# A change to a kernel

A Trainium2 kernel in raw Bass. Each change is traced through the code before it is run; then its result is given, and at the end why.

## The inputs

From the reference program:

~~~python
kernel_name = 'mk_macaron_d2_jaxref_r8_201f1c'
~~~

The reference program's inputs, by name, type and shape:

~~~text
L0_attn_hidden_states: float32 [4, 512, 256]
L0_attn_Wq: float32 [256, 1024]
L0_attn_Wk: float32 [256, 1024]
L0_attn_Wv: float32 [256, 256]
L0_attn_Wg: float32 [256, 256]
L0_attn_Wgk0: float32 [256, 16]
L0_attn_Wgk1: float32 [16, 1024]
L0_attn_bgk1: float32 [1024]
L0_attn_g_norm_w: float32 [32]
L0_attn_Wo: float32 [256, 256]
L0_ffn_gate_weight: float32 [64, 256]
L0_ffn_Wg: float32 [64, 176, 256]
L0_ffn_Wu: float32 [64, 176, 256]
L0_ffn_Wd: float32 [64, 256, 176]
L0_ffn_Sg: float32 [352, 256]
L0_ffn_Su: float32 [352, 256]
L0_ffn_Sd: float32 [256, 352]
L1_attn_W_q: float32 [256, 2048]
L1_attn_W_kv_down: float32 [256, 64]
L1_attn_W_kv_up: float32 [64, 2048]
L1_attn_W_o: float32 [2048, 256]
L1_ffn_Wr: float32 [256, 8]
L1_ffn_We: float32 [8, 256, 256]
L1_ffn_be: float32 [8, 256]
~~~

## The kernel

This version passes the check below. Parts that the changes do not touch are left out, as marked.

~~~python
from contextlib import ExitStack
import concourse.bass as bass
from concourse import mybir
ALU = mybir.AluOpType
ACT = mybir.ActivationFunctionType
AX = mybir.AxisListType.X
F32 = mybir.dt.float32
BF16 = mybir.dt.bfloat16
U32 = mybir.dt.uint32
F32R = mybir.dt.float32r
FP16 = mybir.dt.float16
P = 128
TILE = 32
B, T, D = 4, 512, 256
N = B * T
NT = N // P
TB = T // P
# ... lines 18 to 30 left out
NSUB = T // SUB
E1 = 8
H1, DH, LAT = 16, 128, 64
PAIRS = H1 // 2
# ... lines 35 to 37 left out
        self.eng, self.sem, self.before, self.per, self.n = eng, sem, step * per, per, 0
# ... lines 39 to 51 left out
    def sb(self, name, shape, dt=F32):
        return self.ctx.enter_context(self.nc.sbuf_tensor("sb_" + name, shape, dt))
    def sem(self, name):
        if name not in self.sems:
            if self.cleared:
                self.sems[name] = self.cleared.pop()
            else:
                self.sems[name] = self.ctx.enter_context(self.nc.semaphore(name))
        return self.sems[name]
# ... lines 61 to 66 left out
    def sb(name, shape, dt=F32):
        return ctx.enter_context(nc.sbuf_tensor("sb_" + name, shape, dt))
# ... lines 69 to 80 left out
def load_and_prepare(nc, k, w):
    loaded_ffn = k.sem("w0_ffn_loaded")
    made = k.sem("constants_made")
    with ExitStack() as ctx:
        block = ctx.enter_context(nc.Block())
        @block.sync
        def _(sp):
# ... lines 88 to 93 left out
            for c, (m0, m) in enumerate(MSC):
# ... lines 95 to 136 left out
    for at in range(0, 3 * LRS, LRS):
# ... lines 138 to 148 left out
def dense_experts(nc, k, r, store=None, combine=None):
    stats_done, rstd_ready = k.sem("d_stats_steps"), k.sem("d_rstd_ready")
    xn_ready, xT_raw, xT_ready = k.sem("d_xn_ready"), k.sem("d_xT_psum_ready"), k.sem("d_xT_ready")
    high_ready, low_ready = k.sem("d_xT_high_ready"), k.sem("d_xT_low_ready")
# ... lines 153 to 158 left out
    NP = E1 // 2
    with ExitStack() as ctx:
        sb, ps = scoped(nc, ctx)
# ... lines 162 to 182 left out
        if combine is not None:
# ... lines 184 to 188 left out
        ps_e = [ps(f"d{r}_ps_e{j}", [P, 2, D]) for j in range(NP)]
# ... lines 190 to 199 left out
        def _(pe):
            pe.wait_ge(k.sem("w1_loaded"), 16 * 3)
            def transposed(n, u):
# ... lines 203 to 205 left out
                pe.wait_ge(high_ready, g + 1)
# ... lines 207 to 215 left out
            def pair(n, u, j):
                g = n + r * NT
                pe.wait_ge(pair_free, g * NP + (j + 1))
# ... lines 219 to 225 left out
            def tile(n, u):
                g = n + r * NT
                pe.wait_ge(high_ready, g + 2)
                pe.wait_ge(low_ready, g + 1)
                pair(n, u, 0)
                if live(n + 1):
                    transposed(n + 1, 1 - u)
                pair(n, u, 1)
# ... lines 234 to 237 left out
                pair(n, u, 2)
# ... lines 239 to 241 left out
                pair(n, u, 3)
# ... lines 243 to 247 left out
        def _(act):
            def copies(n, u):
                g = n + r * NT
                act.wait_ge(xT_raw, g + 1)
                act.activation(xT[u][:, :, :], ps_x[:, :, :], ACT.Copy).then_inc(xT_ready, 1)
                act.activation(xTs[u][0][:, :, :], ps_x[:, :, :], ACT.Copy).then_inc(high_ready, 1)
# ... lines 254 to 265 left out
            def tile(n, u):
# ... lines 267 to 270 left out
                act.activation(gateT[:, :], ps_g[:, :], ACT.Copy).then_inc(gateT_ready, 1)
# ... lines 272 to 277 left out
            for c in range(DC):
                act.activation(we[0][:, c, :, :], k.we1[:, c, :, :], ACT.Copy).then_inc(we_high, 1)
# ... lines 280 to 285 left out
        if combine is not None:
# ... lines 287 to 291 left out
        def _(dve):
            if r == 0:
                dve.sem_inc(pair_free, NP)
                for sem in (xT_ready, high_ready, out_ready):
# ... lines 296 to 300 left out
            def statistics(n, u):
                g = n + r * NT
                x = k.X[:, n, :]
                if combine is not None:
# ... lines 305 to 311 left out
            def add(n, u, *which):
                if combine is not None and live(n):
                    for j in which:
                        add_row(dve, k, combine, n, u, rows, j)
            def normalise(n, u):
                g = n + r * NT
                dve.wait_ge(rstd_ready, g + 1)
                dve.tensor_scalar(xn[u][:, :], k.X[:, n, :], mv[u][:, 0:1], rstd[u][:, 0:1],
                                  ALU.subtract, ALU.mult).then_inc(xn_ready, 1)
            def leaders(n, u):
                g = n + r * NT
                s = Steps(dve, k.sem("d_leader_steps"), g, 3)
                dve.wait_ge(high_ready, g + 2)
                dve.tensor_tensor(xTs[u][1][:, :, :], xT[u][:, :, :], xTs[u][0][:, :, :].bitcast(F32),
                                  ALU.subtract).then_inc(low_ready, 1)
# ... lines 327 to 331 left out
                dve.tensor_tensor(gap[:, :], top[:, 1:2], top[:, 0:1], ALU.subtract).then_inc(gap_ready, 1)
# ... lines 333 to 356 left out
            def weigh_even(n, u, j):
                g = n + r * NT
                x = k.X[:, n, :]
                dve.wait_ge(pair_ready, g * NP + (j + 1))
                if j:
                    dve.wait_ge(even_added, g * NP + j)
                dve.scalar_tensor_tensor(out=x, in0=ps_e[j][:, 0, :], scalar=gate[u][:, 2 * j:2 * j + 1], in1=x,
                                         op0=ALU.mult, op1=ALU.add).then_inc(even_added, 1)
            def weigh_odd(n, u, j):
# ... lines 366 to 369 left out
                else:
                    dve.wait_ge(pair_free, g * NP + (NP + j))
# ... lines 372 to 374 left out
            def tile(n, u):
# ... lines 376 to 394 left out
                def add_up():
                    dve.wait_ge(k.sem("d_even_steps"), g * NP + NP)
                    dve.wait_ge(pair_free, g * NP + 2 * NP)
# ... lines 398 to 415 left out
            for c in range(DC):
                dve.wait_ge(we_high, r * DC + c + 1)
                dve.tensor_tensor(we[1][:, c, :, :], k.we1[:, c, :, :], we[0][:, c, :, :].bitcast(F32),
                                  ALU.subtract).then_inc(we_low, 1)
# ... lines 420 to 424 left out
        if store is not None:
# ... lines 426 to 431 left out
def route(nc, k, r):
# ... lines 433 to 449 left out
    with ExitStack() as ctx:
        sb, ps = scoped(nc, ctx)
# ... lines 452 to 526 left out
        def _(pe):
# ... lines 528 to 581 left out
            def down(q, half):
                if half == 0:
                    pe.wait_ge(hid_ready, 2 * (q0 + q + 1))
                if down_bank(q, half) is ps_d and (q0 + q or half):
                    pe.wait_ge(down_used, 2 * (q0 + q) + half)
                for tile in (2 * half, 2 * half + 1):
                    for c, (m0, rows) in enumerate(MSC):
# ... lines 589 to 626 left out
        def _(act):
            def xnT_copy(m):
                act.wait_ge(xT_raw, g0 + m + 1)
                act.activation(xnT[:, :, 2 * m * P:2 * (m + 1) * P].rearrange("p c (i t) -> p i c t", t=P),
                               ps_x[:, :].rearrange("p (i c t) -> p i c t", i=2, c=DC), ACT.Copy).then_inc(xnT_ready, 1)
# ... lines 632 to 652 left out
            def tokens(m):
# ... lines 654 to 657 left out
                for i in range(2):
                    n = 2 * m + i
                    ins = act.activation(hot_tok[m % 2][:, i, :, :], hot[m % 2][:, i, :, :], ACT.Copy,
                                         scale=k.token0[:, n:n + 1])
                ins.then_inc(tokens_ready, 1)
            def gate_up_copies(q, c):
# ... lines 664 to 667 left out
                act.activation(sgate[q % 2][0:rows, c, :], ps_s[0][0:rows, :], ACT.Copy)
                act.activation(sup[q % 2][0:rows, c, :], ps_s[1][0:rows, :], ACT.Copy).then_inc(gu_copied, 1)
# ... lines 670 to 705 left out
        def _(pool):
# ... lines 707 to 720 left out
            def places(m):
# ... lines 722 to 726 left out
                n_off = s.mark(pool.tensor_tensor(off[:, :, :], slots,
                                                  last_axis(posf[m % 2][:, :, :].rearrange("p i j -> p (i j)"), CAP),
                                                  ALU.subtract))
# ... lines 730 to 935 left out
def routed_experts(nc, k, r):
# ... lines 937 to 944 left out
    with ExitStack() as ctx:
        sb, ps = scoped(nc, ctx)
# ... lines 947 to 1025 left out
        def _(act):
            def step(s, u, lap):
                g = s + r * E0
                if live(s, 0):
# ... lines 1030 to 1033 left out
                    act.activation(xT[v][:, :, :], ps_x[v][:, :, :], ACT.Copy).then_inc(xT_ready, 1)
# ... lines 1035 to 1040 left out
                if live(s, 3):
# ... lines 1042 to 1045 left out
                    act.activation(y[v][:, :], ps_y[v][:, :], ACT.Copy).then_inc(y_ready, 1)
# ... lines 1047 to 1089 left out
def linear_attention(nc, k):
    A = 4
    HG = H0 // 2
# ... lines 1093 to 1098 left out
    xn_ready, low_ready, low_split = k.sem("g_xn_ready"), k.sem("g_low_ready"), k.sem("g_low_split")
# ... lines 1100 to 1115 left out
    with ExitStack() as ctx:
        sb, ps = scoped(nc, ctx)
        xn = [sb(f"g_xn{j}", [P, D]) for j in range(TB)]
        xT = [sb(f"g_xT{u}", [P, DC, T]) for u in range(2)]
        low = [sb(f"g_low{u}", [P, T], F32R) for u in range(2)]
        wgk1 = sb("g_wgk", [P, H0 * DK], F32R)
        minus_b = sb("g_minus_b", [P, H0])
        zm = sb("g_zm", [P, 2, HG, T])
        za = sb("g_za", [P, 2, HG, T])
        qp = sb("g_qp", [P, 2, HG, T])
        kp = sb("g_kp", [P, 2, HG, T])
# ... lines 1127 to 1130 left out
        sig = sb("g_sig", [P, T])
        g = sb("g_g", [P, T])
        v = [sb(f"g_v{u}", [P, TB, VH]) for u in range(2)]
        gw = [sb(f"g_gw{u}", [P, T]) for u in range(2)]
# ... lines 1135 to 1146 left out
        sq = sb("g_sq", [P, T])
        ln_ms = sb("g_ln_ms", [P, T])
        rms = sb("g_rms", [P, T])
        on = sb("g_on", [P, 2, T])
# ... lines 1151 to 1153 left out
        ps_o = [ps(f"g_ps_o{u}", [P, T]) for u in range(2)]
# ... lines 1155 to 1185 left out
        def _(pe):
# ... lines 1187 to 1207 left out
            def gate(u, h):
                if u >= U:
                    return
                hh = u % 2 * HG + h
                pe.wait_ge(low_split, batch_of(u) + 1)
                to = take("z", u, h)
                given(pe.matmul(to[:, :], wgk1[:, hh * DK:(hh + 1) * DK], low[batch_of(u) % 2][:, :], start=True, stop=True),
# ... lines 1215 to 1231 left out
            def projected(u, i):
# ... lines 1233 to 1235 left out
                hh = u % 2 * HG + i % HG
                to, x = take("qk", u, i), xT[batch_of(u) % 2]
                for c in range(DC):
                    ins = pe.matmul(to[:, :], weights[:, c, hh * DK:(hh + 1) * DK], x[:, c, :],
# ... lines 1240 to 1293 left out
            def output(b, j):
                if b is None:
# ... lines 1296 to 1301 left out
            def fold(n):
# ... lines 1303 to 1310 left out
                else:
                    for pair in range(2):
                        for hh in range(2):
                            h = 4 * (n - ABSORBS) + 2 * pair + hh
                            ins = pe.matmul(to[hh * LAT:(hh + 1) * LAT, pair * D:(pair + 1) * D], upT[:, h, :],
                                            wo1[:, h, :], start=True, stop=True)
                ins.then_inc(fold_ready, 1)
            def slot(u):
# ... lines 1319 to 1355 left out
                if b_in is not None:
# ... lines 1357 to 1367 left out
                if b_in is not None:
# ... lines 1369 to 1384 left out
        def _(act):
# ... lines 1386 to 1394 left out
            def xT_copies(b):
                for j in range(TB):
                    src = use(act, "tr", b, j)
                    act.activation(xT[b % 2][:, :, tokens(j)], src[:, 0:D].rearrange("p (c t) -> p c t", c=DC),
                                   ACT.Copy).then_inc(freed("tr", b, j), 1)
            def low_copy(b):
                src = use(act, "low", b)
                act.activation(low[b % 2][:, :], src[:, :], ACT.Copy).then_inc(low_ready, 1)
            def gate_parts(u):
                for h in range(HG):
                    hh = u % 2 * HG + h
                    src = use(act, "z", u, h)
                    act.activation(za[:, u % 2, h, :], src[:, :], ACT.Abs, bias=k.bgk1[:, hh:hh + 1]).then_inc(abs_ready, 1)
                    act.activation(zm[:, u % 2, h, :], src[:, :], ACT.Relu, scale=-1.0, bias=minus_b[:, hh:hh + 1])\
# ... lines 1409 to 1426 left out
            def value_copy(u):
                src = use(act, "v", u)
                act.activation(v[u % 2][:, :, :].rearrange("p j n -> p (j n)"), src[:, :], ACT.Copy)\
                   .then_inc(freed("v", u), 1)
            def gate_copies(u):
# ... lines 1432 to 1435 left out
                act.activation(g[:, :], src[:, :], ACT.Copy).then_inc(freed("g", u), 1)
# ... lines 1437 to 1441 left out
            def kT_copy(u, j):
                src = use(act, "kt", u, j)
                act.activation(kT[:, :, :], src[:, :].rearrange("p (h d) -> p h d", h=HG), ACT.Copy)\
                   .then_inc(freed("kt", u, j), 1)
            def kvT_copy(u, j):
                src = use(act, "kv", u, j)
                act.activation(kvT[:, :], src[:, 0:DK], ACT.Copy).then_inc(freed("kv", u, j), 1)
# ... lines 1449 to 1456 left out
            def fold_copy(n):
                act.wait_ge(fold_ready, n + 1)
                src = ps_fold[n % 2]
                if n < ABSORBS:
                    c, h0 = n % DC, n // DC * 8
                    act.activation(k.absorb[:, c, h0 * LAT:(h0 + 8) * LAT], src, ACT.Copy,
                                   scale=DH ** -0.5).then_inc(fold_free, 1)
                else:
                    at = 2 * (n - ABSORBS)
                    act.activation(k.mix[:, at:at + 2, :], src.rearrange("p (a d) -> p a d", d=D),
                                   ACT.Copy).then_inc(fold_free, 1)
            def slot(u):
                r, zs, qs, b_in = 0 <= u < U, u + 2 < U, 0 <= u + 1 < U, loaded_batch(u)
                if b_in is not None:
# ... lines 1471 to 1493 left out
                if b_in is not None:
# ... lines 1495 to 1499 left out
                if b_in is not None:
# ... lines 1501 to 1503 left out
            act.activation(wgk1[:, :], k.wgk1[:, :], ACT.Copy).then_inc(w_high, 1)
            act.activation(k.wo0[:, :, :], k.wo0[:, :, :], ACT.Copy, scale=k.gnorm[:, 0:1]).then_inc(w_high, 1)
# ... lines 1506 to 1538 left out
        def _(dve):
# ... lines 1540 to 1551 left out
            def normalise(b):
                dve.wait_ge(rstd_ready, b + 1)
                for j in range(TB):
                    dve.tensor_scalar(xn[j][:, :], k.X[:, b * TB + j, :], mv[b % 2][:, j, 0:1], rstd[:, j:j + 1],
                                      ALU.subtract, ALU.mult).then_inc(xn_ready, 1)
            def low_parts(b):
# ... lines 1558 to 1560 left out
                dve.tensor_tensor(to[rest, :], src[rest, :], to[rest, :].bitcast(F32), ALU.subtract).then_inc(low_split, 1)
# ... lines 1562 to 1571 left out
            def edges(u):
# ... lines 1573 to 1580 left out
                dve.tensor_tensor(spans[:, 0, :, :], mid[:, :, :], ends[:, :, 0:NSUB], ALU.subtract)
                dve.tensor_tensor(spans[:, 1, :, :], ends[:, :, 1:], ends[:, :, 0:NSUB], ALU.subtract)
                dve.tensor_tensor(spans[:, 2, :, :], ends[:, :, 1:], mid[:, :, :], ALU.subtract).then_inc(edge_ready, 1)
                for h in range(HG):
                    ins = dve.tensor_tensor(za[:, u % 2, h, :].rearrange("p (c s) -> p c s", s=SUB),
                                            zm[:, u % 2, h, :].rearrange("p (c s) -> p c s", s=SUB),
                                            over(mid[:, h, :], SUB), ALU.subtract)
# ... lines 1588 to 1632 left out
            def add_out(b, j):
                if b is None:
# ... lines 1635 to 1637 left out
            def slot(u):
                r, b_in, b_out = 0 <= u < U, loaded_batch(u), output_batch(u)
                n = 2 * u + 10
                kept = s.n
                if u == -2:
                    add_rows(4, range(TOPK))
                    statistics(4)
                    add_rows(5, range(TOPK))
                    statistics(5)
                if r:
                    masked(u, 0)
                for i in range(3):
                    scale(u + 1, i)
                if b_in is not None:
                    normalise(b_in)
                if r:
                    kept = state_added(u, 0, kept)
                add_rows(n, range(4))
                if r:
                    masked(u, 1)
                    kept = state_used(u, 1, kept)
                gate_sums(u + 2, range(1))
                scale(u + 1, 3)
                if u >= 1:
                    normed(u - 1)
                gate_sums(u + 2, range(1, 2))
                scale(u + 1, 4)
                if r:
                    kept = state_added(u, 1, kept)
                add_rows(n, range(4, 6))
                statistics(n)
                if r:
                    masked(u, 2)
                    kept = state_used(u, 2, kept)
                add_out(b_out, 0)
                add_out(b_out, 1)
                gate_sums(u + 2, range(2, 3))
                scale(u + 1, 5)
                gate_sums(u + 2, range(3, 4))
                edges(u + 2)
                scale(u + 1, 6)
                if r:
                    kept = state_added(u, 2, kept)
                add_rows(n + 1, range(3))
                add_out(b_out, 2)
                add_out(b_out, 3)
                if r:
                    masked(u, 3)
                    kept = state_used(u, 3, kept)
                scale(u + 1, 7)
                add_rows(n + 1, range(3, 6))
                statistics(n + 1)
                if b_in is not None:
                    low_parts(b_in)
            dve.memset(ends[:, :, 0:1], 0.0)
            dve.wait_ge(k.sem("w0_loaded"), W0)
            s.mark(dve.tensor_scalar(minus_b[:, :], k.bgk1[:, :], -1.0, None, ALU.mult))
            dve.wait_ge(w_high, 1)
            dve.tensor_tensor(wgk1[LRS:2 * LRS, :], k.wgk1[LRS:2 * LRS, :], wgk1[LRS:2 * LRS, :].bitcast(F32),
                              ALU.subtract).then_inc(w_low, 1)
            for n in range(TB):
                add_rows(n, range(TOPK))
                statistics(n)
            normalise(0)
            low_parts(0)
            for u in range(-2, U):
                slot(u)
            normed(U - 1)
            for j in range(TB):
                add_out(B - 1, j)
def latent_attention(nc, k):
    PER = PAIRS * TB
    NS = B * PER
    NP = B * PAIRS
    TLAG, VLAG = 2, 7
    KB = T // TILE
    NR, RPB = NS // 2, PER // 2
    RING, OSLOTS = 3, PAIRS + 4
    Q_AT = {1: 2, 2: 3, 3: 4, 6: 5, 7: 6, 12: 7, 13: PAIRS, 15: PAIRS + 1}
    MIX_AT = {4: (0, 0), 5: (0, 1), 8: (1, 0), 9: (1, 1)}
    TR_AT = {10: 0, 11: 1}
    LATT_AT, LATK_AT = 14, 0
# ... lines 1720 to 1726 stand in the diff
    lat_copied, lat_spread = k.sem("m_lat_copied"), k.sem("m_lat_spread")
    v_ready, o_copied = k.sem("m_values_ready"), k.sem("m_o_copied")
    def misc_of(d):
        b, e = d // RPB, d % RPB
        if e == LATK_AT and b > 0:
            return ("lat", b)
        if e in Q_AT and b * PAIRS + Q_AT[e] < NP:
            return ("q", b * PAIRS + Q_AT[e])
        if e in MIX_AT and b > 0:
            return ("mix", b - 1, MIX_AT[e][0])
        if e in TR_AT and b + 1 < B:
            return ("tr", b + 1, TR_AT[e])
        if e == LATT_AT and b + 1 < B:
            return ("latT", b + 1)
        return None
    uses = [("tr", 0, 0), ("tr", 0, 1), ("latT", 0), ("q", 0), ("q", 1), ("lat", 0)]
    for d in range(NR):
        if misc_of(d) is not None and misc_of(d) not in uses:
            uses.append(misc_of(d))
    uses += [("mix", B - 1, half) for half in range(2)]
# ... lines 1747 to 1753 stand in the diff
        mv = sb("m_mv", [P, 2, TB, 2])
        ln_var = sb("m_ln_var", [P, TB])
        rstd = sb("m_rstd", [P, TB])
        xn = [sb(f"m_xn{j}", [P, D]) for j in range(TB)]
        xT = [sb(f"m_xT{u}", [P, DC, T]) for u in range(2)]
        latT = [[sb(f"m_latT_{part}{u}", [P, T], F32R) for part in ("high", "low")] for u in range(2)]
# ... lines 1760 to 1765 stand in the diff
        prob = [sb(f"m_prob{u}", [P, 2, T]) for u in range(4)]
        pT = [sb(f"m_pT{u}", [P, 2, TB, KB, TILE]) for u in range(2)]
        oT = [sb(f"m_oT{u}", [P, T]) for u in range(OSLOTS)]
        ps_s = [ctx.enter_context(nc.psum_tensor(f"m_ps_s{u}", [P, 2, T], F32)) for u in range(2)]
        ps_v = ctx.enter_context(nc.psum_tensor("m_ps_v", [P, TB, T], F32))
        block = ctx.enter_context(nc.Block())
        def bank_of(key):
            return ps_v[:, use_at[key] % 2, :]
        def evicted(eng, key):
            eng.wait_ge(bank_free[use_at[key] % 2], use_at[key] // 2 + 1)
        def misc_at(s):
            return s // TB * 2 + s % TB - 1 if s % TB in (1, 2) and s < NS else None
        def last_use(s):
            done = [misc_of(misc_at(x)) for x in range(s) if misc_at(x) is not None]
            done = [use_at[key] for key in done if key is not None]
            return max(done, default=5)
        def rows_of(hh):
            return slice(hh * LAT, (hh + 1) * LAT)
        @block.tensor
        def _(pe):
            pe.wait_ge(k.sem("w1_loaded"), 16 * 3)
            def take(key):
                if use_at[key] >= 2:
                    pe.wait_ge(bank_free[use_at[key] % 2], use_at[key] // 2)
                return bank_of(key)
            def transposed(b, half):
                bank = take(("tr", b, half))
                for j in (2 * half, 2 * half + 1):
                    pe.wait_ge(xn_ready, b * TB + j + 1)
                    for c in range(DC):
                        at = ((j - 2 * half) * DC + c) * P
                        ins = pe.transpose(bank[:, at:at + P], xn[j][:, c * P:(c + 1) * P], k.ident[:, :])
                ins.then_inc(bank_full, 1)
            def latent_columns(b):
                bank = take(("latT", b))
                evicted(pe, ("tr", b, 0))
                evicted(pe, ("tr", b, 1))
                for c in range(DC):
                    ins = pe.matmul(bank[:, :], k.wkv1[:, c, :], xT[b % 2][:, c, :], start=(c == 0), stop=(c == DC - 1))
                ins.then_inc(bank_full, 1)
            def latent_rows(b):
                bank = take(("lat", b))
                for j in range(TB):
                    for c in range(DC):
                        ins = pe.matmul(bank[:, j * LAT:(j + 1) * LAT], xT[b % 2][:, c, j * P:(j + 1) * P],
                                        k.wkv1[:, c, 0:LAT], start=(c == 0), stop=(c == DC - 1))
                ins.then_inc(bank_full, 1)
            def queries(pair):
                b, p = pair // PAIRS, pair % PAIRS
                bank = take(("q", pair))
                evicted(pe, ("tr", b, 0))
                evicted(pe, ("tr", b, 1))
                for c in range(DC):
                    ins = pe.matmul(bank[:, :], k.absorb[:, c, p * P:(p + 1) * P], xT[b % 2][:, c, :],
                                    start=(c == 0), stop=(c == DC - 1))
                ins.then_inc(bank_full, 1)
            def mixed(b, t, to):
                pe.wait_ge(o_copied, (b + 1) * PAIRS)
                for p in range(PAIRS):
                    ins = pe.matmul(to, oT[(b * PAIRS + p) % OSLOTS][:, t * P:(t + 1) * P], k.mix[:, p, :],
                                    start=(p == 0), stop=(p == PAIRS - 1))
                return ins
            def scores(s):
# ... lines 1829 to 1835 stand in the diff
                cols = slice(t * P, (t + 1) * P)
                for hh in range(2):
                    pe.matmul(to[:, hh, :], q[:, hh, cols], latT[b % 2][0][:, :], start=True, stop=False)
                    ins = pe.matmul(to[:, hh, :], q[:, hh, cols], latT[b % 2][1][:, :], start=False, stop=True)
                ins.then_inc(s_ready, 1)
            def values(pair, half):
                b, of = pair // PAIRS, pT[pair % 2]
                if half == 0:
                    pe.wait_ge(turned, TB * (pair + 1))
                    pe.wait_ge(lat_spread, 256 * (b + 1))
                    if pair:
                        pe.wait_ge(o_copied, pair)
                    last = last_use(TB * pair + VLAG)
                    for n in (last - 1, last):
                        evicted(pe, uses[n])
                for kb in range(half * KB // 2, (half + 1) * KB // 2):
                    for a in range(TB):
                        rows = slice(a * TILE, (a + 1) * TILE)
                        for hh in range(2):
                            ins = pe.matmul(ps_v[rows_of(hh), a, 0:P], lat_rows[b % 2][rows, kb // TB, kb % TB, :],
                                            of[rows, hh, :, kb, :], start=(kb == 0), stop=(kb == KB - 1))
                if half == 1:
                    ins.then_inc(v_ready, 1)
            transposed(0, 0)
            transposed(0, 1)
            latent_columns(0)
            queries(0)
            queries(1)
            latent_rows(0)
            def miscellany(d):
                b, e = d // RPB, d % RPB
                key = misc_of(d)
                if key is None:
                    return
                if d >= 2:
                    pe.wait_ge(o_copied, values_before(TB * (d // 2) + 1))
                if key[0] == "lat":
                    latent_rows(b)
                elif key[0] == "q":
                    queries(key[1])
                elif key[0] == "mix":
                    half, t = MIX_AT[e]
                    bank = take(key) if t == 0 else bank_of(key)
                    ins = mixed(b - 1, 2 * half + t, bank[:, t * D:(t + 1) * D])
                    if t == 1:
                        ins.then_inc(bank_full, 1)
                elif key[0] == "tr":
                    transposed(b + 1, TR_AT[e])
                else:
                    latent_columns(b + 1)
            def values_before(s):
                return max(0, (s - VLAG - 2) // TB + 1)
            for s in range(NS + VLAG - 2):
                if s < NS:
                    scores(s)
                if s >= VLAG and (s - VLAG) % TB < 2:
                    values((s - VLAG) // TB, (s - VLAG) % TB)
                if misc_at(s) is not None:
                    miscellany(misc_at(s))
            pe.wait_ge(o_copied, NP)
            bank = take(("mix", B - 1, 0))
            for t in range(2):
                ins = mixed(B - 1, t, bank[:, t * D:(t + 1) * D])
            ins.then_inc(bank_full, 1)
            bank = take(("mix", B - 1, 1))
            for t in range(2):
                ins = mixed(B - 1, 2 + t, bank[:, t * D:(t + 1) * D])
            ins.then_inc(bank_full, 1)
        @block.scalar
        def _(act):
            act.preload_act_table_set("natural_log_exp_and_others")
            def full(key):
                act.wait_ge(bank_full, use_at[key] + 1)
            def log_variance(b):
                act.wait_ge(stats_done, (b + 1) * 2 * TB)
                act.activation(ln_var[:, :], mv[:, b % 2, :, 1], ACT.Ln, bias=k.eps[:, 0:1]).then_inc(ln_steps, 1)
            def inverse_deviation(b):
                act.wait_ge(ln_steps, 2 * b + 1)
                if b:
                    act.wait_ge(xn_ready, b * TB)
                act.activation(rstd[:, :], ln_var[:, :], ACT.Exp, scale=-0.5).then_inc(ln_steps, 1)
            def xT_copy(b, half):
                full(("tr", b, half))
                key = ("tr", b, half)
                act.activation(xT[b % 2][:, :, 2 * half * P:2 * (half + 1) * P].rearrange("p c (j t) -> p j c t", t=P),
                               bank_of(key).rearrange("p (j c t) -> p j c t", j=2, c=DC), ACT.Copy)\
                   .then_inc(bank_free[use_at[key] % 2], 1)
            def latT_high(b):
# ... lines 1924 to 1935 stand in the diff
                    if s >= 4 and hh == 0:
                        act.wait_ge(turned, s - 3)
                    act.activation(prob[s % 4][:, hh, :], ps_s[s % 2][:, hh, :], ACT.Exp, bias=nmax[s % 2][:, hh:hh + 1],
                                   accum_out=rsum[s % 2][:, hh:hh + 1]).then_inc(p_ready, 1)
            def oT_copy(pair):
                act.wait_ge(v_ready, pair + 1)
                act.activation(oT[pair % OSLOTS][:, :].rearrange("p (t a i) -> p a t i", a=TB, i=TILE),
                               ps_v[:, :, 0:P].rearrange("p a (t i) -> p a t i", i=TILE), ACT.Copy).then_inc(o_copied, 1)
            log_variance(0)
            inverse_deviation(0)
            xT_copy(0, 0)
            xT_copy(0, 1)
            latT_high(0)
            q_high(0)
            q_high(1)
            def miscellany(d):
                b, e = d // RPB, d % RPB
                if e in Q_AT and b * PAIRS + Q_AT[e] < NP:
                    q_high(b * PAIRS + Q_AT[e])
                if b + 1 < B:
                    if e in TR_AT:
                        xT_copy(b + 1, TR_AT[e])
                    if e == LATT_AT:
                        latT_high(b + 1)
                    if e == 5:
                        log_variance(b + 1)
                    if e == 6:
                        inverse_deviation(b + 1)
            for s in range(NS + VLAG + 1):
                if s >= VLAG + 2 and (s - VLAG - 2) % TB == 0:
                    oT_copy((s - VLAG - 2) // TB)
                if s < NS:
                    exps(s)
                if misc_at(s) is not None:
                    miscellany(misc_at(s))
        @block.sync
        def _(sp):
            for b in range(B):
                sp.wait_ge(lat_copied, b + 1)
                if b >= 2:
                    sp.wait_ge(v_ready, (b - 1) * PAIRS)
                for a in range(TB):
                    for c in range(TB):
                        sp.dma_start(lat_rows[b % 2][a * TILE:(a + 1) * TILE, :, c, :], lat[c * TILE:(c + 1) * TILE, :, :])\
# ... lines 1980 to 1991 stand in the diff
                dve.wait_ge(bank_full, use_at[key] + 1)
            def statistics(b, j):
                dve.bn_stats(raw[:, j, :], k.X[:, b * TB + j, :]).then_inc(stats_done, 1)
            def moments(b, j):
                dve.wait_ge(stats_done, b * 2 * TB + TB + j)
                dve.bn_aggr(mv[:, b % 2, j, :], raw[:, j, :]).then_inc(stats_done, 1)
            def normalise(b, j):
                dve.wait_ge(ln_steps, 2 * b + 2)
                if b:
                    full(("tr", b - 1, j // 2))
                dve.tensor_scalar(xn[j][:, :], k.X[:, b * TB + j, :], mv[:, b % 2, j, 0:1], rstd[:, j:j + 1],
                                  ALU.subtract, ALU.mult).then_inc(xn_ready, 1)
            def latT_low(b):
                dve.wait_ge(high_ready, high_at[("latT", b)])
# ... lines 2006 to 2018 stand in the diff
                if b:
                    dve.wait_ge(lat_spread, 256 * b)
                dve.tensor_copy(lat[:, :, :], bank_of(key)[:, 0:TB * LAT].rearrange("p (t l) -> p t l", l=LAT))\
                   .then_inc(bank_free[use_at[key] % 2], 1)
                dve.wait_ge(bank_free[use_at[key] % 2], use_at[key] // 2 + 1)
                dve.sem_inc(lat_copied, 1)
            def add_out(b, half):
                key = ("mix", b, half)
                full(key)
                x = k.X[:, b * TB + 2 * half:b * TB + 2 * half + 2, :]
                dve.tensor_tensor(x, bank_of(key).rearrange("p (n d) -> p n d", d=D), x, ALU.add)\
                   .then_inc(bank_free[use_at[key] % 2], 1)
            def inverse(s):
                dve.wait_ge(p_ready, 2 * (s + 1))
                if s >= 2:
                    dve.wait_ge(scaled, 2 * (s - 1))
                dve.reciprocal(rinv[s % 2][:, :], rsum[s % 2][:, :]).then_inc(inv_ready, 1)
            def row_max(s):
                dve.wait_ge(s_ready, s + 1)
                dve.tensor_reduce(nmax[s % 2][:, :], ps_s[s % 2][:, :, :], AX, ALU.max, negate=True).then_inc(nmax_ready, 1)
            def probs_turned(s):
                pair, t = s // TB, s % TB
                dve.wait_ge(scaled, 2 * (s + 1))
                if t == 0 and pair >= 2:
                    dve.wait_ge(v_ready, pair - 1)
                dve.transpose(pT[pair % 2][:, :, t, :, :].rearrange("p h b i -> p h (b i)"),
                              prob[s % 4][:, :, :]).then_inc(turned, 1)
            for j in range(TB):
                statistics(0, j)
            for j in range(TB):
                dve.wait_ge(stats_done, TB + j)
                moments(0, j)
# ... lines 2051 to 2063 stand in the diff
                    lat_copy(b)
                if e in MIX_AT and MIX_AT[e][1] == 1 and b > 0:
                    add_out(b - 1, MIX_AT[e][0])
            def preparations(d):
                b, e = d // RPB, d % RPB
                if b + 1 < B:
                    if e < TB:
                        statistics(b + 1, e)
                    if e == TB:
                        for j in range(TB):
                            moments(b + 1, j)
                    if e in (7, 8):
                        for j in (2 * e - 14, 2 * e - 13):
                            normalise(b + 1, j)
            for s in range(NS + TLAG):
                d = misc_at(s)
                if s < NS:
                    row_max(s)
                if s >= TLAG:
                    probs_turned(s - TLAG)
                if s < NS:
                    inverse(s)
                if d is not None:
                    evictions(d)
                    preparations(d)
            for half in range(2):
                add_out(B - 1, half)
def expert_layer(nc, k, r):
    with ExitStack() as ctx:
        k.wgu = [ctx.enter_context(nc.sbuf_tensor(f"e{r}_wgu{u}", [P, DC, 2 * M0], F32)) for u in range(AHEAD)]
        k.wdn = [ctx.enter_context(nc.sbuf_tensor(f"e{r}_wdn{u}", [MH, 2, D], F32)) for u in range(AHEAD)]
        k.xn = [ctx.enter_context(nc.sbuf_tensor(f"e{r}_xn{u}", [P, 2, D], F32)) for u in range(XB)]
        k.gathered = [xn[0:CAP, 0, :] for xn in k.xn]
        route(nc, k, r)
        routed_experts(nc, k, r)
class Counted:
    def __init__(self, eng, sem, base):
        self.eng, self.sem, self.n = eng, sem, base
    def mark(self, ins):
        ins.then_inc(self.sem, 1)
        self.n += 1
        return self.n
    def after(self, n):
        self.eng.wait_ge(self.sem, n)
def macaron(nc, w, out):
    with ExitStack() as ctx:
        k = Kit(nc, ctx)
        Steps.passed = k.sem("passed")
        k.w, k.dve_steps, k.pool_steps = w, 0, 0
        k.X = k.sb("x", [P, NT, D])
        k.row_raw = k.sb("row_raw", [P, NT, 6])
        k.row_mv = k.sb("row_mv", [P, NT, 2])
        k.row_rstd = k.sb("row_rstd", [P, NT])
        k.gateT = k.sb("gateT", [P, DC, E0])
        k.sguT = k.sb("sguT", [P, DC, 2 * MS])
        k.sdT = k.sb("sdT", [P, 3, D])
        k.wr1 = k.sb("wr1", [P, DC, E1])
        k.wkv1 = k.sb("wkv1", [P, DC, 2 * LAT])
        k.be1 = k.sb("be1", [P, D])
        k.absorb = k.sb("absorb", [P, DC, H1 * LAT])
        k.mix = k.sb("mix", [P, PAIRS, D])
        k.ident = k.sb("ident", [P, P])
        k.before_bf = k.sb("before_bf", [P, P], BF16)
        k.ones_bf = k.sb("ones_bf", [P, P], BF16)
        k.causal = k.sb("causal", [P, SUB])
        k.chunk_keep = k.sb("chunk_keep", [P, T])
        k.eps = k.sb("eps", [P, 1])
        k.zeros = k.sb("zeros", [P, P])
        k.last_slot = k.sb("last_slot", [E0, CAP])
        k.iota64 = k.sb("iota64", [P, E0])
        k.iota_slot = k.sb("iota_slot", [P, CAP])
        k.token0 = k.sb("token0", [P, NT])
        k.token1 = k.sb("token1", [P, NT])
        k.weight = k.sb("weight", [P, NT, TOPK])
        k.slot = k.sb("slot", [P, NT, TOPK], U32)
        k.table = k.sb("table", [CAP, E0], U32)
        k.xn_rows = nc.dram_tensor("xn_rows", [N, D], F32, kind="Internal").ap()
        k.slot_rows = nc.dram_tensor("slot_rows", [E0 * CAP, D], F32, kind="Internal").ap()
        with ExitStack() as attention:
            def own(name, shape):
# ... lines 2144 to 2160 left out
def arrange(a):
# ... lines 2162 to 2168 left out
    return {
        "x": c(a["L0_attn_hidden_states"].reshape(N, D)),
        "wqT1": c(a["L1_attn_W_q"].T), "upT1": c(a["L1_attn_W_kv_up"].T), "wo1": c(a["L1_attn_W_o"]),
        "gateT": c(a["L0_ffn_gate_weight"].T),
        "sguT": c(np.concatenate([a["L0_ffn_Sg"].T, a["L0_ffn_Su"].T], axis=1)),
        "sdT": c(a["L0_ffn_Sd"].T),
        "wvg": c(np.concatenate([a["L0_attn_Wv"], a["L0_attn_Wg"]], axis=1)),
        "wgk0": c(a["L0_attn_Wgk0"]), "wgk1": c(a["L0_attn_Wgk1"]),
        "bgk1": c(a["L0_attn_bgk1"].reshape(H0, DK).T), "gnorm": c(np.tile(a["L0_attn_g_norm_w"], P // DV).reshape(P, 1)),
# ... lines 2178 to 2188 left out
def kernel(**inputs):
# ... lines 2190 to 2196 left out
    return result.results[0]["out"].reshape(B, T, D)
~~~

## The check

Each version is built for the chip and then run in the instruction-level simulator with its race detector on. The run must end, and the outputs must be finite and agree with the reference within bounds. A version can fail by a data race, a semaphore race, a deadlock, NaN or inf, wrong values, a read of memory that it has not written, or a refusal by the build. The simulator fills memory that was never written with NaN and refuses most reads of bytes that still belong to an earlier tile. The race detector takes semaphore waits and drains, with what follows from them, as order. Queue order serves between TensorE's matmuls and transposes, except in the row-tile case below; on another engine it does not order a compute instruction's write after an earlier compute instruction's read, whatever the distance. It also counts as data races, when nothing orders them, two engines on one PSUM bank and 32-partition quadrant, reads included; two matmuls from different row tiles of one tiling mode into one bank and quadrant; and two Pool instructions in which different Q7 cores both read or both write the same 16 partitions, the cores being counted from each operand's start partition. A wait on an engine's compute instruction covers its earlier compute instructions. Most reads of SBUF or PSUM bytes last written under another tensor's name are refused, padding included.

## Change 1, to the kernel above

~~~diff
--- before.py
+++ after.py
@@ -1720,7 +1720,7 @@
     stats_done, ln_steps = k.sem("m_stats_steps"), k.sem("m_ln_steps")
     xn_ready = k.sem("m_xn_ready")
     bank_full, bank_free = k.sem("m_bank_full"), [k.sem(f"m_bank_free{v}") for v in range(2)]
-    high_ready = k.sem("m_high_parts_ready")
+    high_ready, q_ready = k.sem("m_high_parts_ready"), k.sem("m_queries_ready")
     s_ready, nmax_ready, p_ready = k.sem("m_scores_ready"), k.sem("m_neg_max_ready"), k.sem("m_probs_ready")
     inv_ready, scaled = k.sem("m_inverse_ready"), k.sem("m_normalised")
     turned = k.sem("m_probs_turned")
@@ -1747,7 +1747,7 @@
     use_at = {key: n for n, key in enumerate(uses)}
     assert all(n == use_at[key] for n, key in enumerate(uses))
     halves = [key for key in uses if key[0] in ("latT", "q")]
-    high_at = {key: n + 1 for n, key in enumerate(halves)}
+    high_at = {key: sum(1 if x[0] == "latT" else 2 for x in halves[:n + 1]) for n, key in enumerate(halves)}
     with ExitStack() as ctx:
         sb, ps = scoped(nc, ctx)
         raw = sb("m_raw", [P, TB, 6])
@@ -1760,6 +1760,7 @@
         lat = sb("m_lat", [P, TB, LAT])
         lat_rows = [sb(f"m_lat_rows{u}", [P, TB, TB, LAT]) for u in range(2)]
         qa = [sb(f"m_qa{u}", [P, 2, T], F32R) for u in range(RING)]
+        q_whole = [sb(f"m_q_whole{u}", [P, T]) for u in range(2)]
         nmax = [sb(f"m_nmax{u}", [P, 2]) for u in range(2)]
         rsum = [sb(f"m_rsum{u}", [P, 2]) for u in range(2)]
         rinv = [sb(f"m_rinv{u}", [P, 2]) for u in range(2)]
@@ -1829,7 +1830,7 @@
                 pair, t = s // TB, s % TB
                 b, q, to = s // PER, qa[pair % RING], ps_s[s % 2]
                 if t == 0:
-                    evicted(pe, ("q", pair))
+                    pe.wait_ge(q_ready, 2 * (pair + 1))
                     evicted(pe, ("latT", b))
                 if s >= 2:
                     pe.wait_ge(p_ready, 2 * (s - 1))
@@ -1924,12 +1925,16 @@
                 full(("latT", b))
                 act.activation(latT[b % 2][0][:, :], bank_of(("latT", b)), ACT.Copy).then_inc(high_ready, 1)
             def q_high(pair):
-                full(("q", pair))
+                key = ("q", pair)
+                full(key)
                 if pair >= RING:
                     act.wait_ge(s_ready, TB * (pair - RING + 1))
                 for hh in range(2):
-                    ins = act.activation(qa[pair % RING][rows_of(hh), hh, :], bank_of(("q", pair))[rows_of(hh), :], ACT.Copy)
-                ins.then_inc(high_ready, 1)
+                    act.activation(qa[pair % RING][rows_of(hh), hh, :], bank_of(key)[rows_of(hh), :], ACT.Copy)\
+                       .then_inc(high_ready, 1)
+                if pair >= 2:
+                    act.wait_ge(q_ready, 2 * (pair - 1))
+                act.activation(q_whole[pair % 2][:, :], bank_of(key), ACT.Copy).then_inc(bank_free[use_at[key] % 2], 1)
             def exps(s):
                 act.wait_ge(nmax_ready, s + 1)
                 for hh in range(2):
@@ -1980,12 +1985,27 @@
                           .then_inc(lat_spread, 16)
         @block.gpsimd
         def _(pool):
+            def q_low(pair):
+                q, key = qa[pair % RING], ("q", pair)
+                pool.wait_ge(high_ready, high_at[key])
+                evicted(pool, key)
+                for hh in range(2):
+                    pool.tensor_tensor(q[rows_of(1 - hh), hh, :], q_whole[pair % 2][rows_of(hh), :],
+                                       q[rows_of(hh), hh, :].bitcast(F32), ALU.subtract).then_inc(q_ready, 1)
+                    pool.wait_ge(q_ready, 2 * pair + hh + 1)
+            q_low(0)
+            q_low(1)
             for s in range(NS):
                 pool.wait_ge(inv_ready, s + 1)
                 for hh in range(2):
                     part = prob[s % 4][:, hh, :]
                     pool.tensor_tensor(part, part, rinv[s % 2][:, hh:hh + 1].to_broadcast([P, T]), ALU.mult)\
                         .then_inc(scaled, 1)
+                if misc_at(s) is not None:
+                    key = misc_of(misc_at(s))
+                    if key is not None and key[0] == "q":
+                        pool.wait_ge(scaled, 2 * (s + 1))
+                        q_low(key[1])
         @block.vector
         def _(dve):
             def full(key):
@@ -2006,13 +2026,6 @@
                 key = ("latT", b)
                 dve.tensor_tensor(latT[b % 2][1][:, :], bank_of(key), latT[b % 2][0][:, :].bitcast(F32),
                                   ALU.subtract).then_inc(bank_free[use_at[key] % 2], 1)
-            def q_low(pair):
-                q, key = qa[pair % RING], ("q", pair)
-                dve.wait_ge(high_ready, high_at[key])
-                for hh in range(2):
-                    ins = dve.tensor_tensor(q[rows_of(1 - hh), hh, :], bank_of(key)[rows_of(hh), :],
-                                            q[rows_of(hh), hh, :].bitcast(F32), ALU.subtract)
-                ins.then_inc(bank_free[use_at[key] % 2], 1)
             def lat_copy(b):
                 key = ("lat", b)
                 full(key)
@@ -2051,13 +2064,9 @@
             for j in range(TB):
                 normalise(0, j)
             latT_low(0)
-            q_low(0)
-            q_low(1)
             lat_copy(0)
             def evictions(d):
                 b, e = d // RPB, d % RPB
-                if e in Q_AT and b * PAIRS + Q_AT[e] < NP:
-                    q_low(b * PAIRS + Q_AT[e])
                 if e == LATT_AT and b + 1 < B:
                     latT_low(b + 1)
                 if e == LATK_AT and b > 0:
~~~

### Trace

1. Hunks in order.
- Hunk 1 adds semaphore `q_ready` ("m_queries_ready").
- Hunk 2 makes `high_at` cumulative: 1 per latT, 2 per q.
- Hunk 3 adds `q_whole`, two [128, 512] fp32 SBUF tensors.
- Hunk 4: `scores` at t == 0 waits on `q_ready` instead of `evicted(pe, ("q", pair))`.
- Hunk 5: `q_high` increments `high_ready` on each half, then copies the whole bank into `q_whole[pair % 2]` and increments `bank_free`.
- Hunk 6: Pool gets `q_low`, called for pairs 0 and 1, then inside the loop over s.
- Hunks 7 and 8 remove `q_low` and its calls from Vector.

2. Constants: PAIRS = 8, TB = 4, PER = 32, NS = 128, NP = 32, RPB = 16, RING = 3. `misc_at(s)` gives d = 2*(s//4) + s%4 - 1 for s%4 in (1, 2). So e=1 falls at s=2, e=2 at 5, e=3 at 6, e=6 at 13, e=7 at 14, e=12 at 25, e=13 at 26, e=15 at 30.

3. Does `high_at` match the increments? `halves` runs latT0, q0, q1, q2 to q6, q7, q8, latT1, q9. Values are 1, 3, 5, 7, 9, 11, 13, 15, 17, 19, 20, 22. The Scalar prologue is `latT_high(0)`, `q_high(0)`, `q_high(1)`: counts 1, 3, 5. Its `miscellany` then goes by d, with Q_AT and LATT_AT on different e, so q8 ends at 19 and latT1 at 20. For b = 3, e = 13 gives pair 32, refused both by `misc_of` and by the Scalar condition. The counts agree, and only Scalar increments this semaphore.

4. Are the new operands legal? GpSimd may not touch PSUM, by the Trainium skill's page on PSUM. `pool.tensor_tensor` reads `q_whole` and `qa`, both SBUF, so that rule is kept; the Scalar copy does the evacuation. Both inputs start at `rows_of(hh)`, partition 0 or 64, all shapes are [64, 512], and only the output starts at the other half. The output is F32R with the same operand form that Vector had. `q_whole` is plain fp32, so high plus low remains the full value. For pair 0, hh = 0 puts low parts on partitions 64 to 127 of plane 0 and hh = 1 on 0 to 63 of plane 1, as before.

5. Are the Pool instructions ordered across Q7 cores? The scale covers 128 partitions, so core 4 handles 64 to 79. `q_low` at hh = 0 writes from partition 64, where core 0 handles 64 to 79. That would be a race without a wait. Before `q_low` in the loop stands `pool.wait_ge(scaled, 2 * (s + 1))`; at s = 2 this is 6, all increments of scales 0 to 2. After hh = 0 of pair 0 the wait is `q_ready` >= 1, after hh = 1 it is 2, and the next scale or `q_low(1)` follows that. For pair 4 the waits are 9 and 10. Every change of core mapping has a completion wait.

6. Does Pool read finished bytes? `pool.wait_ge(high_ready, high_at[key])` covers both high halves. `evicted(pool, key)` waits for `bank_free[use_at[key] % 2]` >= use//2 + 1. q0 is use 3: bank 1, count 2. Use 1 (tr) supplies count 1 and q0's whole copy supplies count 2. Uses of one bank are serialized by PE's `take`, so no other increment can supply it. The `q_whole` bytes are therefore written under that name before the read.

7. Can `q_whole` be overwritten too early? Pair 2 reuses buffer 0 behind `q_ready` >= 2, which is both reads of pair 0. Pair 4 waits for 6, the end of pair 2. Pair 31 waits for 60, the end of pair 29. This closes with `act.wait_ge(q_ready, 2 * (pair - 1))`.

8. Can `qa` be overwritten while read? Pair 3 reuses ring 0: Scalar waits `s_ready` >= 4, so scores 0 to 3 are complete. Pool's low write follows `high_ready`, hence the same wait. Pool's old reads of pair 0 precede PE's scores through `q_ready` >= 2. PE's reads for pair 0 follow `q_ready` >= 2, which follows both Scalar's high writes and Pool's low writes.

9. PSUM banks: `ps_v` banks 0 and 1 serve miscellany and values. The last Scalar access of a q bank carries the `bank_free` increment and covers the two earlier reads. PE's next `take` and the `evicted` waits in `values` see that increment. Vector no longer reads the q bank, so there is one reader engine fewer.

10. Is there a cycle? The tightest place is s = 6, pair 4. Scalar, after exps(6), waits `s_ready` >= 8, that is scores(7). PE's scores(7) waits `p_ready` >= 12, exps(5), already past. `q_ready` >= 6 comes from q_low(2) at Pool's s = 2. PE's values(0) at s = 7 wants q4 evicted, which Scalar gives after scores(7). Pool stops in q_low(4) until that copy, then goes on to scale 7. Vector's probs_turned(5) at s = 7 needs `scaled` >= 12, already supplied. Scalar's exps(7) needs nmax(7) and `turned` >= 4, from scales 0 to 3. No cycle.

11. Other trips. At s = 13 PE's miscellany wants `o_copied` >= 2; Scalar does oT_copy(1) at the start of s = 13, and values(1) was issued by s = 12. Its `turned` >= 8 needs scale 7, past q_low(4). At s = 14 pair 6 waits `s_ready` >= 16, scores(15), which needs exps(13). Pair 7 is made at s = 25 and used at 28; pair 9 at 30 and used at 36; pair 12 at s = 38 waits for scores(39), used at 48. In batch 3 pair 31 is made at s = 121 and used at 124.

12. What did Vector lose? Its wait on `high_ready` for q. `row_max` overwrites `nmax` behind `s_ready`, whose PE side waited `p_ready`. `rinv` has its `scaled` wait. `latT_low` still waits for its own high part, and `normalise` has `ln_steps` and `full(("tr", ...))`. `raw` is rewritten long after `ln_steps` proved the moments complete. Nothing remaining leaned on the removed wait.

13. Space: the growth is 4 KiB per partition. Allocations outside this phase are in left-out lines, so the total cannot be formed. Besides `q_whole`, the phase's own large tensors come to roughly 113 KiB: prob 16, pT 32, oT 24, qa 12, xT 8, latT 8, lat_rows 8, xn 4, lat 1. The semaphore is one more name, taken from cleared ones where available.

14. Weighing. No fault was met. The riskiest new access is Pool's partition-shifted write in `q_low` beside the full-width scales, closed by `pool.wait_ge(scaled, 2 * (s + 1))` and `pool.wait_ge(q_ready, 2 * pair + hh + 1)`. What remains is the uncounted space and the hidden lines. The forecast is a pass.

Verdict before the run: it passes the check (chance of passing: 87 in 100).

### Result

The version passed the check. It also gave the right result on a Trainium2 chip.

## Why change 1 passed

A near version failed with a data race:

~~~text
RaceCondition: Serialization hazard (Pool instruction with Q7 core 0 reading SBUF partitions 64-79 then Pool instruction with Q7 core 4 reading SBUF partitions 64-79): the earlier instruction is Pool instruction #426 and engine Pool is only synchronized with Pool instructions through #424 when the current instruction issues; two Q7 cores both reading, or both writing, the same 16 SBUF partitions at the same time can corrupt data and hang the Pool engine (seen on trn2 hardware). Make the Pool engine wait for the earlier instruction's completion before it issues the current one.
Earlier instruction:
[cut]
~~~

From that version to this one:

~~~diff
--- before.py
+++ after.py
@@ -1831,5 +1831,5 @@
                 b, q, to = s // PER, qa[pair % RING], ps_s[s % 2]
                 if t == 0:
-                    pe.wait_ge(q_ready, pair + 1)
+                    pe.wait_ge(q_ready, 2 * (pair + 1))
                     evicted(pe, ("latT", b))
                 if s >= 2:
@@ -1934,5 +1934,5 @@
                        .then_inc(high_ready, 1)
                 if pair >= 2:
-                    act.wait_ge(q_ready, pair - 1)
+                    act.wait_ge(q_ready, 2 * (pair - 1))
                 act.activation(q_whole[pair % 2][:, :], bank_of(key), ACT.Copy).then_inc(bank_free[use_at[key] % 2], 1)
             def exps(s):
@@ -1991,7 +1991,7 @@
                 evicted(pool, key)
                 for hh in range(2):
-                    ins = pool.tensor_tensor(q[rows_of(1 - hh), hh, :], q_whole[pair % 2][rows_of(hh), :],
-                                             q[rows_of(hh), hh, :].bitcast(F32), ALU.subtract)
-                ins.then_inc(q_ready, 1)
+                    pool.tensor_tensor(q[rows_of(1 - hh), hh, :], q_whole[pair % 2][rows_of(hh), :],
+                                       q[rows_of(hh), hh, :].bitcast(F32), ALU.subtract).then_inc(q_ready, 1)
+                    pool.wait_ge(q_ready, 2 * pair + hh + 1)
             q_low(0)
             q_low(1)
@@ -2005,4 +2005,5 @@
                     key = misc_of(misc_at(s))
                     if key is not None and key[0] == "q":
+                        pool.wait_ge(scaled, 2 * (s + 1))
                         q_low(key[1])
         @block.vector
~~~

The easiest place to break is where Pool changes between the half-width `q_low` subtractions and the full-width scale of `prob`. With `hh` = 1 the inputs start at partition 64, so core 0 reads 64-79. The scale starts at partition 0, so core 4 reads 64-79.

The near version had only `ins.then_inc(q_ready, 1)` after the loop and no Pool wait on it. Its message names core 0 reading 64-79 in Pool instruction #426, then core 4 reading the same partitions, with Pool synchronized only through #424. Core 0 on those partitions as a reader fits only the `hh` = 1 subtraction. The later instruction is likely the next scale; the operand text is cut.

This version puts `pool.wait_ge(q_ready, 2 * pair + hh + 1)` after each half, so the `hh` = 1 subtraction has completed before any scale. For the opposite change, `pool.wait_ge(scaled, 2 * (s + 1))` stands before `q_low(key[1])`. What happens with that wait alone missing was not run.

The deciding rule, two Q7 cores both reading or both writing the same 16 partitions, comes from the message and the stated check. The GPSIMD skill page adds that consecutive Pool instructions do not synchronise the cores.

The trace in hindsight. The forecast was right. Step 5 decided it: it found both changes of core mapping and the completion wait at each, with values 6, then 1 and 2, then 9 and 10 for pair 4, all of which recount. The `high_at` list, the `q_whole` reuse waits (2, 6, 60), the trips at s = 6, 13, 14, 38 and 121, and the 113 KiB sum also recount. Step 13 left the space total open because of left-out lines. The pass settles that doubt, and the chip run gave the right result.

To carry over. When half-width work starting at partition 64 moves onto Pool beside full-width Pool work, map cores from each operand's start partition. Then look for a Pool wait on the earlier instruction's completion at every change between the two, in both directions.
